# A change to a kernel

A Trainium2 kernel in raw Bass. Each change is traced through the code before it is run; then its result is given, and at the end why.

## The inputs

From the reference program:

~~~python
kernel_name = 'mk_adaln_ffn_d2_seqx_r8_9e7c70'
~~~

The reference program's inputs, by name, type and shape:

~~~text
x: float32 [32, 32, 256]
itok_B_1_198: int32 [32]
itok_B_0_7: int32 [32]
L0_cond_weights: float32 [200, 32, 32]
L0_ffn_ln1_w: float32 [256]
L0_ffn_ln2_w: float32 [256]
L0_ffn_wq: float32 [256, 2048]
L0_ffn_wk: float32 [256, 512]
L0_ffn_wv: float32 [256, 512]
L0_ffn_wo: float32 [2048, 256]
L0_ffn_qnorm_w: float32 [2048]
L0_ffn_knorm_w: float32 [512]
L0_ffn_router_w: float32 [256, 8]
L0_ffn_router_bias: float32 [8]
L0_ffn_wg: float32 [8, 256, 128]
L0_ffn_wu: float32 [8, 256, 128]
L0_ffn_wd: float32 [8, 128, 256]
L1_cond_weights: float32 [8, 32, 32]
L1_ffn_gate_w: float32 [16, 256]
L1_ffn_gate_b: float32 [16]
L1_ffn_w1_shared: float32 [256, 176]
L1_ffn_w2_shared: float32 [176, 256]
L1_ffn_w3_shared: float32 [256, 176]
L1_ffn_w1_routed: float32 [16, 256, 176]
L1_ffn_w2_routed: float32 [16, 176, 256]
L1_ffn_w3_routed: float32 [16, 256, 176]
~~~

## The kernel

This version passes the check below. Parts that the changes do not touch are left out, as marked.

~~~python
import concourse.bass as bass
from concourse import mybir
from contextlib import ExitStack
F32 = mybir.dt.float32
F32R = mybir.dt.float32r
BF16 = mybir.dt.bfloat16
I32 = mybir.dt.int32
U32 = mybir.dt.uint32
ALU = mybir.AluOpType
ACT = mybir.ActivationFunctionType
AX = mybir.AxisListType
P = 128
BANK = 512
def adaln_moe_program(nc, x, idx01, cw0, lnw12, wq, wk, wv, wo, qn_w, kn_w,
# ... lines 15 to 17 left out
    B, C, D = x.shape
    BT = P // C
    T = B // BT
    NT = B * C
    KD = D // P
    DH = 128
    H = wq.shape[1] // DH
    KV = wk.shape[1] // DH
    REP = H // KV
    HALF = 32
    E0 = router_w.shape[1]
    E1 = gate_wT.shape[1]
    HID = w1r.shape[2]
    NR = E1 * HID // P
# ... lines 32 to 35 left out
    SCALE = float(DH) ** -0.5
    QK = H + KV
    NPIECE = (H + 2 * KV) * DH // BANK
# ... lines 39 to 41 left out
    x_v = x.rearrange("(t a) c d -> (a c) t d", a=BT)
    out_v = out.rearrange("(t a) c d -> (a c) t d", a=BT)
    top = ExitStack()
    with top:
        def sb(name, shape, dt=F32, ctx=top):
            return ctx.enter_context(nc.sbuf_tensor(name, shape, dt))
        def sem(name):
            return top.enter_context(nc.semaphore(name))
        bank = [top.enter_context(nc.psum_tensor(f"bank{i}", [P, BANK], F32)) for i in range(4)]
# ... lines 51 to 58 left out
        gbias = sb("gbias", [P, E1])
# ... lines 60 to 65 left out
        gw = sb("gw", [P, KD, E1])
        gw_h = sb("gw_h", [P, KD, E1], F32R)
        gw_l = sb("gw_l", [P, KD, E1], F32R)
        sigT = sb("sigT", [max(E0, E1), NT])
# ... lines 70 to 72 left out
        crows = sb("crows", [P, 2, T, C])
        ph1 = ExitStack()
        wqkv_h = sb("wqkv_h", [P, NPIECE, KD, BANK], F32R, ph1)
        raw = ExitStack()
        wqkv = sb("wqkv", [P, NPIECE, KD, BANK], F32, raw)
        raw.close()
        wqkv_l = sb("wqkv_l", [P, NPIECE, KD, BANK], F32R, ph1)
        wo_h = sb("wo_h", [P, H, D], F32R, ph1)
        raw = ExitStack()
        wo_raw = sb("wo_raw", [P, H, D], F32, raw)
        raw.close()
        wo_l = sb("wo_l", [P, H, D], F32R, ph1)
        wa = sb("wa", [P, QK, DH], F32, ph1)
        wb = sb("wb", [P, QK, 2 * HALF], F32, ph1)
        rot = sb("rot", [P, QK, 2 * HALF], F32, ph1)
        qk = sb("qk", [P, QK, DH], F32, ph1)
        mask = sb("mask", [P, C], F32, ph1)
        cosT = sb("cosT", [P, 2 * HALF], F32, ph1)
        sinT = sb("sinT", [P, 2 * HALF], F32, ph1)
        hn = sb("hn", [P, D], F32, ph1)
        hT_h = sb("hT_h", [P, KD, P], F32R, ph1)
        hT_l = sb("hT_l", [P, KD, P], F32R, ph1)
        junk = sb("junk", [P, 5, BANK], BF16, ph1)
        junkx = sb("junkx", [P, D], BF16, ph1)
        qkss = sb("qkss", [P, 5], F32, ph1)
# ... lines 98 to 109 stand in the diff
        ph0.close()
        oT_l = sb("oT_l", [P, H, BT, C], F32R, ph1)
        ph1.close()
        ph2 = ExitStack()
        wg_s = sb("wg_s", [P, E0, KD, P], F32, ph2)
        wu_s = sb("wu_s", [P, E0, KD, P], F32, ph2)
        wd_s = sb("wd_s", [P, E0, D], F32, ph2)
        w1_s = sb("w1_s", [P, KD, (NR + NS) * P], F32, ph2)
        w3_s = sb("w3_s", [P, KD, (NR + NS) * P], F32, ph2)
        sel0 = sb("sel0", [P, E0, P], BF16, ph2)
        sel1 = sb("sel1", [P, NR + NS, P], BF16, ph2)
        outT = sb("outT", [P, KD, NT], F32, ph2)
        hn2 = outT[:, :, :].rearrange("p k n -> p (k n)").rearrange("p (t d) -> p t d", d=D)
        featT_h = sb("featT_h", [P, KD, NT], F32R, ph2)
        featT_l = sb("featT_l", [P, KD, NT], F32R, ph2)
        w2_s = sb("w2_s", [P, NR + NS, D], F32, ph2)
        combT = sb("combT", [P, NT], BF16, ph2)
        wA_h = [sb(f"wA_h{i}", [P, KD, P], F32R, ph2) for i in range(2)]
        wA_l = [sb(f"wA_l{i}", [P, KD, P], F32R, ph2) for i in range(2)]
        wB_h = [sb(f"wB_h{i}", [P, KD, P], F32R, ph2) for i in range(2)]
        wB_l = [sb(f"wB_l{i}", [P, KD, P], F32R, ph2) for i in range(2)]
        wC_h = [sb(f"wC_h{i}", [P, D], F32R, ph2) for i in range(2)]
        wC_l = [sb(f"wC_l{i}", [P, D], F32R, ph2) for i in range(2)]
        gate_s = sb("gate_s", [P, BANK], F32, ph2)
        prod = sb("prod", [P, 2, BANK], F32, ph2)
# ... lines 135 to 137 left out
        EM = max(E0, E1)
# ... lines 139 to 144 left out
        comb3 = sb("comb3", [P, T, 3 * EM + 2], BF16, ph2)
# ... lines 146 to 158 left out
        s_zero1 = sem("wbd1_zeroed")
        s_wh = sem("piece_high")
        s_wl = sem("piece_low")
        s_wtab = sem("rope_tables")
        s_c0 = sem("cond0_rows")
        s_res = sem("cond0_copied")
        s_ssq = sem("squares_summed")
        s_ms = sem("mean_squares")
        s_rms = sem("rms_ready")
        s_hn = sem("hn_ready")
        s_hT = sem("hT_transposed")
        s_hTh = sem("hT_high")
        s_hTl = sem("hT_low")
        s_k = sem("k_ready")
        s_v = sem("v_ready")
        s_q = sem("q_ready")
        s_kss = sem("k_squares")
        s_qss = sem("q_squares")
        s_kms = sem("k_mean")
        s_qsum = sem("q_squares_summed")
        s_qms = sem("q_mean")
        s_kr = sem("k_rms")
        s_qr = sem("q_rms")
        s_kpost = sem("k_scaled")
# ... lines 183 to 189 stand in the diff
        s_sc = sem("scores_ready")
        s_sm = sem("scores_masked")
        s_mx = sem("scores_max")
        s_sub = sem("scores_less_max")
        s_exp = sem("exp_done")
        s_sum2 = sem("exp_sums")
# ... lines 196 to 202 stand in the diff
        s_ol = sem("oT_low")
        s_wo = sem("wo_done")
        s_x1 = sem("x1_ready")
        s_dve = sem("dve_chain")
        s_pool = sem("pool_chain")
        s_w0 = [sem(f"moe0_w_loaded{i}") for i in range(2)]
        s_w1 = [sem("moe1_w_loaded")]
        s_pad = sem("shared_padding_zeroed")
        s_hn2 = sem("hn2_ready")
        s_x2 = sem("x2_ready")
        s_fT = [sem(f"featT_transposed{i}") for i in range(2)]
        s_fTh = [sem(f"featT_high{i}") for i in range(2)]
        s_fTl = [sem(f"featT_low{i}") for i in range(2)]
        s_rwh = sem("router_w_high")
        s_rwl = sem("router_w_low")
        s_sgT = [sem(f"sigmoid_transposed{i}") for i in range(2)]
        s_lg = [sem(f"logits{i}") for i in range(2)]
        s_sig = [sem(f"sigmoid{i}") for i in range(2)]
        s_cb3 = [sem(f"comb_parts{i}") for i in range(2)]
        s_cbT = [sem(f"combT_transposed{i}") for i in range(2)]
        s_cz = sem("combT_zeroed")
        s_cbc = [sem(f"combT_first_rows_copied{i}") for i in range(2)]
        s_cbd = [sem(f"combT_last_rows_copied{i}") for i in range(2)]
        s_wsh = [sem(f"chunk_wab_high{i}") for i in range(2)]
# ... lines 227 to 247 left out
        X0, X1, X2, X3 = bank
        tr_bank = [X0, X1, X0, qbanks[:, 3, :], X0]
        o_bank = [X0, X1, X2, X3]
# ... lines 251 to 255 left out
        moes = [dict(sems=s_w0, runs=[(0, E0, True)], E=E0, K=TOPK0, sel=sel0),
                dict(sems=s_w1, runs=[(0, NR, False), (NR, NS, True)], E=E1, K=TOPK1, sel=sel1)]
# ... lines 258 to 265 left out
        def _(sp):
            sp.dma_start(idx[:], idx01).then_inc(s_idx, 16)
            sp.dma_start(xin[:, 0, :], x_v[:, 0, :]).then_inc(s_x[0], 16)
            def load_piece(n):
# ... lines 270 to 272 left out
                else:
                    h = (n - NPIECE) * 4
                    sp.dma_start(wo_raw[:, h:h + 4, :],
                                 wo[h * DH:(h + 4) * DH, :].rearrange("(h p) n -> p h n", p=P)).then_inc(s_wst[n], 16)
# ... lines 277 to 300 left out
            for lo, s in ((0, s_w0[0]), (half, s_w0[1])):
                e = slice(lo, lo + half)
# ... lines 303 to 305 left out
            def load_units(src, shr, dst):
                nr = NR * P
                for k in range(KD):
                    sp.dma_start(dst[:, k, 0:nr].rearrange("p (e c) -> p e c", e=E1),
# ... lines 310 to 327 left out
        def _(pe):
            def passes(dst, lh, ll, rh, rl, start, stop):
                pe.matmul(dst, lh, rh, start=start, stop=False)
                pe.matmul(dst, lh, rl, start=False, stop=False)
                return pe.matmul(dst, ll, rh, start=False, stop=stop)
# ... lines 333 to 338 left out
            def columns(dst, n):
                for k in range(KD):
                    last = passes(dst, hT_h[:, k, :], hT_l[:, k, :], wqkv_h[:, n, k, :], wqkv_l[:, n, k, :],
                                  k == 0, k == KD - 1)
                return last
            def rows_T(t):
                pe.wait_ge(s_hn, t + 1)
                for k in range(KD):
                    last = pe.transpose(X2[:, k * P:(k + 1) * P], hn[:, k * P:(k + 1) * P], ident[:])
                last.then_inc(s_hT, 1)
            def heads_T(n):
                for i in range(4):
                    h = H + i if n == 0 else (n - 1) * REP + i
                    last = pe.transpose(tr_bank[n][:, i * P:(i + 1) * P], qk[:, h, :], ident[:])
                last.then_inc(s_tr, 1)
            def scores(g):
                for a in range(BT):
                    u = (g * BT + a) * C
                    last = pe.matmul(X1[:, u:u + C], qT[:, a, g, :, :].rearrange("p r c -> p (r c)"), kT[:, g, a, :],
                                     start=True, stop=True)
                if g == KV - 1:
                    last.then_inc(s_sc, 1)
            def probs_T():
                for g in range(KV):
                    last = pe.transpose(X1[:, g * P:(g + 1) * P],
# ... lines 364 to 371 stand in the diff
                                  oT_l[:, h, :, :].rearrange("p a c -> p (a c)"),
                                  wo_h[:, h, :], wo_l[:, h, :], h == 0, h == H - 1)
                if hi == H:
                    last.then_inc(s_wo, 1)
            def features0(t):
                pe.wait_ge(s_hn2, t + 1)
                if t >= 4:
                    pe.wait_ge(s_fTl[0], t - 3)
                b = qbanks[:, t % 4, 0:KD * P].rearrange("p (k n) -> p k n", k=KD)
                for k in range(KD):
                    last = pe.transpose(b[:, k, :], hn2[:, t, k * P:(k + 1) * P], ident[:])
                last.then_inc(s_fT[0], 1)
            def step(t, par, q=True, mid=True, wo=True, t0=False, end=False):
                if mid and not wo:
                    pe.wait_ge(s_hTl, t + 1)
                    columns(X2[:], 0).then_inc(s_k, 1)
                    pe.wait_ge(s_vc, t)
                    columns(X3[:], 1).then_inc(s_v, 1)
                if mid:
                    pe.wait_ge(s_krot, t)
                    if wo:
                        pe.wait_ge(s_ol, KV * t - 7)
                    heads_T(0)
                    pe.wait_ge(s_qrot, 2 * t - 1)
                    if wo:
                        pe.wait_ge(s_ol, KV * t - 6)
                    heads_T(1)
                if q and (wo or not mid):
                    pe.wait_ge(s_hTl, t + 1)
                    if wo:
                        pe.wait_ge(s_ol, KV * t - 5)
# ... lines 403 to 408 left out
                if q and (wo or not mid):
                    if wo:
                        pe.wait_ge(s_ol, KV * t - 4)
                    if t0:
                        pe.wait_ge(s_wl, 2)
                    columns(X3[:], 1).then_inc(s_v, 1)
# ... lines 415 to 419 left out
                if t0:
                    pe.wait_ge(s_x[1], 16)
                    pe.wait_ge(s_wbd[0], 2 * BT)
                    cond0(1, T // 2)
                    pe.wait_ge(s_wbd[0], 3 * BT)
# ... lines 425 to 435 left out
                    heads_T(4)
                    scores(1)
                if q and (wo or not mid):
                    q_columns(1, 2)
                if mid:
                    pe.wait_ge(s_trA, 2 * t)
                    scores(2)
                    pe.wait_ge(s_trD, 3 * t)
                    scores(3)
                if q:
                    q_columns(0 if mid and not wo else 2, 4)
                    pe.wait_ge(s_kpost, t + 1)
                    rows_T(t + 1)
                if wo:
                    if q:
                        pe.wait_ge(s_vc, t + 1)
                    pe.wait_ge(s_ol, KV * t - 4)
                    output(0, FRONT)
                if end:
                    for i in range(4):
                        features0(i)
                if mid:
                    pe.wait_ge(s_p, t)
                    probs_T()
# ... lines 460 to 466 stand in the diff
                        pe.wait_ge(s_hTl, t + 2)
                    values(2, 1 - par)
                    if wo:
                        pe.wait_ge(s_x1, t - 1)
                    else:
                        pe.wait_ge(s_vc, t + 1)
                    values(3, 1 - par)
            pe.wait_ge(s_x[0], 16)
            pe.wait_ge(s_wbd[0], BT)
            cond0(0, 1)
            pe.wait_ge(s_cst, 16 * 2)
            rows_T(0)
            step(0, 0, mid=False, wo=False, t0=True)
            step(1, 1, wo=False)
            pe.wait_ge(s_wl, NPIECE + NWO)
            with pe.Fori(1, T // 2) as i:
                step(2 * i, 0)
                step(2 * i + 1, 1)
            step(T, 0, q=False, end=True)
            def features1(t):
                pe.wait_ge(s_x2, t + 1)
                if t >= 4:
                    pe.wait_ge(s_fTl[1], t - 3)
                b = qbanks[:, t % 4, 0:KD * P].rearrange("p (k n) -> p k n", k=KD)
# ... lines 491 to 494 left out
            def logits(m, hf):
                E, w_h, w_l = [(E0, rw_h, rw_l), (E1, gw_h, gw_l)][m]
                pe.wait_ge(s_fTl[m], (hf + 1) * T // 2)
                r = slice(hf * BANK, (hf + 1) * BANK)
                for k in range(KD):
                    last = passes([bV, bP][hf][0:E, :], w_h[:, k, :], w_l[:, k, :],
# ... lines 501 to 509 left out
            def weight_rows(m, E):
                pe.wait_ge(s_cb3[m], 1)
                n = 3 * E + 2 * m
                for t in range(T):
                    cb = qbanks[:, t // 4, :].bitcast(BF16)
                    last = pe.transpose(cb[0:n, (t % 4) * P:(t % 4 + 1) * P], comb3[:, t, 0:n], identb[:])
                    if t % 4 == 3:
                        last.then_inc(s_cbT[m], 1)
            def mixture(m):
                sel, E = moes[m]["sel"], moes[m]["E"]
                def down(q, n, start, stop):
# ... lines 521 to 524 left out
                    for d in range(KD):
                        cs = slice(d * P, (d + 1) * P)
                        last = passes(qbanks[:, d * NH + hf, :], wC_h[j][:, cs], wC_l[j][:, cs],
# ... lines 528 to 539 left out
                def half_product(b, w_h, w_l, hf):
                    r = slice(hf * BANK, (hf + 1) * BANK)
                    for k in range(KD):
                        last = passes(b[:], w_h[:, k, :], w_l[:, k, :], featT_h[:, k, r], featT_l[:, k, r],
                                      k == 0, k == KD - 1)
                    return last
                def weights(q, n, first):
                    if not (first and n < 2):
                        pe.wait_ge(s_act[m], 4 * q + n - 1)
                    r = slice(n % 2 * BANK, (n % 2 + 1) * BANK)
# ... lines 550 to 597 left out
            pe.wait_ge(s_ol, KV * T - 1)
            logits(0, 0)
            pe.wait_ge(s_ol, KV * T)
# ... lines 601 to 606 left out
            pe.wait_ge(s_wbd[1], BT)
# ... lines 608 to 618 left out
        def _(act_e):
            act_e.dma_start(rowno[:], c_rowno).then_inc(s_idx, 16)
            def piece_high(n):
                act_e.wait_ge(s_wst[n], 16)
                if n < NPIECE:
                    nc.scalar.activation(wqkv_h[:, n, :, :], wqkv[:, n, :, :], ACT.Copy).then_inc(s_wh, 1)
                else:
                    r = slice(4 * (n - NPIECE), 4 * (n - NPIECE) + 4)
                    nc.scalar.activation(wo_h[:, r, :], wo_raw[:, r, :], ACT.Copy).then_inc(s_wh, 1)
            def squares0(lo, hi):
                for t in range(lo, hi):
                    act_e.wait_ge(s_res, t + 1)
                    if t:
                        act_e.wait_ge(s_ssq, t)
                    nc.scalar.activation(junkx[:], x1[:, t, :], ACT.Square,
                                         accum_out=ssq[:, t:t + 1]).then_inc(s_ssq, 1)
            def heads_copy(t, n):
                act_e.wait_ge(s_tr, NTR * t - 4 + n)
                nc.scalar.activation(qT[:, :, n - 1, :, :].rearrange("p a r c -> p r a c"),
                                     tr_bank[n][:, :].rearrange("p (r a c) -> p r a c", r=REP, a=BT),
                                     ACT.Copy).then_inc(s_trA, 1)
            def rows_high(t):
                act_e.wait_ge(s_hT, t + 1)
                for k in range(KD):
                    last = nc.scalar.activation(hT_h[:, k, :], X2[:, k * P:(k + 1) * P], ACT.Copy,
                                                scale=lnw[:, 0, k:k + 1])
                last.then_inc(s_hTh, 1)
            def q_squares(t, n, mid):
                act_e.wait_ge(s_q, 4 * t + n + 1)
                if mid and n == 0:
                    act_e.wait_ge(s_qsum, t)
                nc.scalar.activation(junk[:, n, :], qbanks[:, n, :], ACT.Square,
                                     accum_out=qkss[:, n:n + 1]).then_inc(s_qss, 1)
            def kv(t, par, mid):
                act_e.wait_ge(s_k, t + 1)
                if mid:
# ... lines 655 to 661 stand in the diff
                r = slice(t * P, (t + 1) * P)
                if m == 0:
                    for k in range(KD):
                        last = nc.scalar.activation(featT_h[:, k, r], b[:, k, :], ACT.Copy,
                                                    scale=lnw[:, 1, k:k + 1])
                    last.then_inc(s_fTh[m], 1)
                else:
                    nc.scalar.activation(featT_h[:, :, r], b, ACT.Copy).then_inc(s_fTh[m], 1)
            def step(t, par, q=True, mid=True, wo=True, t0=False, end=False):
                if mid and not wo:
                    kv(t, par, mid)
                if mid:
                    heads_copy(t, 1)
                if q and (wo or not mid):
                    kv(t, par, mid)
                if t0:
                    squares0(1, T // 2)
                    piece_high(3)
                    squares0(T // 2, T)
                    piece_high(4)
                    piece_high(5)
                if mid:
                    heads_copy(t, 3)
                if q and (wo or not mid):
                    for n in range(3):
                        q_squares(t, n, mid)
                if mid:
                    act_e.wait_ge(s_sub, t)
                    nc.scalar.activation(prob[:, :, :], sm[:, :, :], ACT.Exp, scale=SCALE).then_inc(s_exp, 1)
                if end:
                    for i in range(4):
                        features_high(0, i)
                if q:
                    for n in range(0 if mid and not wo else 3, 4):
                        q_squares(t, n, mid)
                    rows_high(t + 1)
                if mid:
# ... lines 699 to 706 stand in the diff
                                             o_bank[g][:, :].rearrange("p (a r c) -> p r a c", a=BT, c=C),
                                             ACT.Copy).then_inc(s_oh, 1)
                if wo:
                    act_e.wait_ge(s_x1, t - 1)
                    act_e.wait_ge(s_ssq, t + T - 2)
                    u = bass.ds(t - 2, 1)
                    nc.scalar.activation(junkx[:], x1[:, u, :].rearrange("p a d -> p (a d)"),
                                         ACT.Square, accum_out=ssq[:, u]).then_inc(s_ssq, 1)
            piece_high(0)
            piece_high(1)
            squares0(0, 1)
            act_e.wait_ge(s_cst, 16 * 2)
            rows_high(0)
            piece_high(2)
# ... lines 721 to 727 stand in the diff
                step(2 * i, 0)
                step(2 * i + 1, 1)
            act_e.wait_ge(s_cst2, 16 * 5)
            nc.scalar.activation(rw_h[:], rw[:], ACT.Copy).then_inc(s_rwh, 1)
            nc.scalar.activation(gw_h[:], gw[:], ACT.Copy).then_inc(s_rwh, 1)
            step(T, 0, q=False, end=True)
            def sigmoid(m, hf):
                E = moes[m]["E"]
                act_e.wait_ge(s_lg[m], hf + 1)
                nc.scalar.activation(sigT[0:E, hf * BANK:(hf + 1) * BANK], [bV, bP][hf][0:E, :],
                                     ACT.Sigmoid).then_inc(s_sig[m], 1)
            def comb_copy(m, E):
                n = 3 * E + 2 * m
                act_e.wait_ge(s_cz, 1)
                act_e.wait_ge(s_cbT[m], 1)
                nc.scalar.activation(combT[0:n, 0:BANK], qbanks[0:n, 0, :].bitcast(BF16)[:, 0:BANK],
                                     ACT.Copy).then_inc(s_cbc[m], 1)
            def split_ab(m, c, j, later):
                if later:
                    act_e.wait_ge(s_U[m], 2 * c - 2)
                    act_e.wait_ge(s_wsl[m], c - 1)
                wa_s, wb_s, _ = chunk_weights(m, c)
                nc.scalar.activation(wA_h[j][:], wa_s, ACT.Copy)
                nc.scalar.activation(wB_h[j][:], wb_s, ACT.Copy).then_inc(s_wsh[m], 1)
            def run_mixture(m):
                q_all = sum(n for _, n, _ in moes[m]["runs"]) // 2
                def split_c(c, j, later):
# ... lines 755 to 757 left out
                    nc.scalar.activation(wC_h[j][:], chunk_weights(m, c)[2], ACT.Copy).then_inc(s_wch[m], 1)
                def high(q, n, later):
# ... lines 760 to 762 left out
                    nc.scalar.activation(act_h[:, n, :], act[:, n % 2, :], ACT.Copy).then_inc(s_ah[m], 1)
                def pair(q, first, second, gated, more):
                    for n in range(4):
# ... lines 766 to 771 left out
                        nc.scalar.activation(gate_s[:], bT[:], ACT.Silu if gated else ACT.Copy).then_inc(s_fst[m], 1)
# ... lines 773 to 812 left out
                for i in range(2):
                    act_e.wait_ge(s_D[m], 4 * q_all - 1 + i)
                    nc.scalar.activation(outT[:, 0, i * BANK:(i + 1) * BANK], qbanks[:, i, :],
                                         ACT.Copy).then_inc(s_mx0[m][i], 1)
# ... lines 817 to 824 left out
            nc.scalar.activation(junkx[:], x1[:, T - 1, :], ACT.Square,
                                 accum_out=ssq[:, T - 1:T]).then_inc(s_ssq, 1)
            features_high(0, T - 1)
            run_mixture(0)
            for t in range(T):
                features_high(1, t)
                if t == 5:
                    sigmoid(1, 0)
            run_mixture(1)
        @block.gpsimd
        def _(pool):
            nc.gpsimd.memset(mhalf[:], -0.5).then_inc(s_zero, 1)
            nc.gpsimd.memset(wbd0[:], 0.0).then_inc(s_zero, 1)
            nc.gpsimd.memset(x1[:, T, :], 0.0).then_inc(s_zero, 1)
            nc.gpsimd.memset(rms[:, T:T + 1], 0.0).then_inc(s_zero, 1)
            def gather(m, t, s):
                nc.gpsimd.indirect_dma_start(
                    crows[:, m, t, :], None, [cw0, cw1][m].rearrange("s c d -> (s c) d"),
                    bass.IndirectOffsetOnAxis(ap=cidx[:, m, t:t + 1].bitcast(U32), axis=0),
                ).then_inc(s, 16)
            pool.wait_ge(s_cidx, 1)
            gather(0, 0, s_crow[0])
            for t in range(1, 4):
                gather(0, t, s_crow[1])
            pool.wait_ge(s_ms, 1)
# ... lines 850 to 856 stand in the diff
                nc.gpsimd.tensor_tensor(wA_l[j][:], wa_s, wA_h[j][:].bitcast(F32), ALU.subtract)
                nc.gpsimd.tensor_tensor(wB_l[j][:], wb_s, wB_h[j][:].bitcast(F32),
                                        ALU.subtract).then_inc(s_wsl[m], 1)
            def root(lo, hi):
                pool.wait_ge(s_ms, 3 + max(0, lo - (T - 3)))
                nc.gpsimd.tensor_tensor(rms[:, lo:hi], rms[:, lo:hi], mhalf[:, lo:hi], ALU.pow).then_inc(s_rms, 1)
            def sum_rows(lo, hi):
                pool.wait_ge(s_x1, hi)
                for t in range(lo, hi):
                    nc.gpsimd.tensor_tensor(xin[:, t, :], xin[:, t, :], x1[:, t, :], ALU.add).then_inc(s_xs, 1)
            def step(t, par, q=True, mid=True, k=True, end=False):
                if q and k:
                    pool.wait_ge(s_kms, t + 1)
                    nc.gpsimd.tensor_tensor(qkr[:, 1:2], qkr[:, 1:2], mhalf[:, 0:1], ALU.pow).then_inc(s_kr, 1)
                    pool.wait_ge(s_kpost, t + 1)
                    nc.gpsimd.tensor_tensor(qk[:, H:QK, 0:2 * HALF], qk[:, H:QK, 0:2 * HALF], rot[:, H:QK, :],
                                            ALU.add).then_inc(s_krot, 1)
                if end:
                    root(0, T - 2)
                if mid:
                    pool.wait_ge(s_mx, t)
                    nc.gpsimd.tensor_tensor(sm[:], sm[:], smax[:].unsqueeze(2).broadcast_to([P, KV * BT, C]),
                                            ALU.subtract).then_inc(s_sub, 1)
                if mid:
                    pool.wait_ge(s_sum, t)
                    nc.gpsimd.tensor_tensor(prob[:], prob[:], psm[:].unsqueeze(2).broadcast_to([P, KV * BT, C]),
# ... lines 883 to 886 left out
                if q:
                    for i in range(2):
                        r = slice(i * H // 2, (i + 1) * H // 2)
# ... lines 890 to 918 left out
            def run_mixture(m):
                q_all = sum(n for _, n, _ in moes[m]["runs"]) // 2
                def split_c(c, j):
                    pool.wait_ge(s_wch[m], c + 1)
                    nc.gpsimd.tensor_tensor(wC_l[j][:], chunk_weights(m, c)[2], wC_h[j][:].bitcast(F32),
                                            ALU.subtract).then_inc(s_wcl[m], 1)
                def low(q, n):
                    pool.wait_ge(s_ah[m], 4 * q + n + 1)
                    nc.gpsimd.tensor_tensor(act_l[:, n, :], act[:, n % 2, :], act_h[:, n, :].bitcast(F32),
                                            ALU.subtract).then_inc(s_al[m], 1)
# ... lines 929 to 956 left out
        def _(dve):
            chain = [0]
            def then(ins):
                chain[0] += 1
                ins.then_inc(s_dve, 1)
                dve.wait_ge(s_dve, chain[0])
            V = nc.vector
            dve.wait_ge(s_idx, 16 * 2)
            V.tensor_scalar(cidx[:], idx[:], float(C), rowno[:, 0:1], ALU.mult, ALU.add).then_inc(s_cidx, 1)
            def piece_low(n):
                dve.wait_ge(s_wh, n + 1)
                if n < NPIECE:
                    V.tensor_tensor(wqkv_l[:, n, :, :], wqkv[:, n, :, :], wqkv_h[:, n, :, :].bitcast(F32),
                                    ALU.subtract).then_inc(s_wl, 1)
                else:
                    r = slice(4 * (n - NPIECE), 4 * (n - NPIECE) + 4)
                    V.tensor_tensor(wo_l[:, r, :], wo_raw[:, r, :], wo_h[:, r, :].bitcast(F32),
                                    ALU.subtract).then_inc(s_wl, 1)
            def place(m, wbd, lo, hi):
                for a in range(BT):
                    r = slice(a * C, (a + 1) * C)
# ... lines 978 to 992 left out
            def tables(h0, h1):
# ... lines 994 to 997 left out
                then(last)
                then(V.tensor_tensor(wa[:, h0:h1, 0:2 * HALF], wa[:, h0:h1, 0:2 * HALF],
                                     cosT[:, :].unsqueeze(1).broadcast_to([P, h1 - h0, 2 * HALF]), ALU.mult))
            def scaled_heads(r, src, h0, h1):
                V.scalar_tensor_tensor(qk[:, h0:h1, :].rearrange("p h d -> p (h d)"), src, r,
                                       wa[:, h0:h1, :].rearrange("p h d -> p (h d)"), ALU.mult, ALU.mult)
                sv = src.rearrange("p (h d) -> p h d", d=DH)
# ... lines 1005 to 1008 left out
            def heads_copy(t, n):
# ... lines 1010 to 1012 left out
                else:
                    V.tensor_copy(qT[:, :, n - 1, :, :].rearrange("p a r c -> p r a c"),
                                  tr_bank[n][:, :].rearrange("p (r a c) -> p r a c", r=REP, a=BT)).then_inc(s_trD, 1)
            def rows_low(t):
                dve.wait_ge(s_hTh, t + 1)
                for k in range(KD):
                    last = V.scalar_tensor_tensor(hT_l[:, k, :], X2[:, k * P:(k + 1) * P], lnw[:, 0, k:k + 1],
                                                  hT_h[:, k, :].bitcast(F32), ALU.mult, ALU.subtract)
# ... lines 1021 to 1023 left out
                V.tensor_scalar(rms[:, lo:hi], ssq[:, lo:hi], 1.0 / D, EPS, ALU.mult, ALU.add).then_inc(s_ms, 1)
            def scaled_rows(lo, hi):
                dve.wait_ge(s_rms, 3 + max(0, lo - (T - 3)))
                for t in range(lo, hi):
                    V.tensor_scalar(hn2[:, t, :], x1[:, t, :], rms[:, t:t + 1], None, ALU.mult).then_inc(s_hn2, 1)
            def features_low(m, t):
                dve.wait_ge(s_fTh[m], t + 1)
                b = qbanks[:, t % 4, 0:KD * P].rearrange("p (k n) -> p k n", k=KD)
                r = slice(t * P, (t + 1) * P)
                if m == 0:
                    for k in range(KD):
                        last = V.scalar_tensor_tensor(featT_l[:, k, r], b[:, k, :], lnw[:, 1, k:k + 1],
                                                      featT_h[:, k, r].bitcast(F32), ALU.mult, ALU.subtract)
                    last.then_inc(s_fTl[m], 1)
                else:
                    V.tensor_tensor(featT_l[:, :, r], b, featT_h[:, :, r].bitcast(F32),
                                    ALU.subtract).then_inc(s_fTl[m], 1)
            def step(t, par, q=True, mid=True, wo=True, t0=False, end=False):
                if mid:
                    heads_copy(t, 0)
                if q:
                    dve.wait_ge(s_kss, t + 1)
                    V.tensor_scalar(qkr[:, 1:2], qkss[:, 4:5], 1.0 / (KV * DH), EPS, ALU.mult, ALU.add).then_inc(s_kms, 1)
                if mid:
                    heads_copy(t, 2)
# ... lines 1049 to 1054 stand in the diff
                    heads_copy(t, 4)
                if mid and not wo:
                    piece_low(NPIECE + 1)
                if end:
                    mean_squares(0, T - 2)
                if t0:
                    rows0(1, T // 2)
                    dve.wait_ge(s_crow[2], 16 * (T - T // 2))
                    place(0, wbd0, T // 2, T)
                    piece_low(2)
                    rows0(T // 2, T)
                    piece_low(3)
                    dve.wait_ge(s_ssq, T)
                    V.tensor_scalar(rms[:, 1:T], ssq[:, 1:T], 1.0 / D, EPS, ALU.mult, ALU.add).then_inc(s_ms, 1)
                    piece_low(4)
                    dve.wait_ge(s_rms, 2)
                if q:
                    dve.wait_ge(s_hT, t + 1)
                    u = bass.ds(t + 1, 1)
                    V.tensor_scalar(hn[:], x1[:, u, :].rearrange("p a d -> p (a d)"), rms[:, u], None,
                                    ALU.mult).then_inc(s_hn, 1)
                if t0:
                    piece_low(5)
                    dve.wait_ge(s_tab[1], 16 * 2)
                    tables(0, H)
                if mid:
                    dve.wait_ge(s_sc, t)
                    V.tensor_tensor(sm[:], X1[:, :].rearrange("p (u c) -> p u c", c=C),
                                    mask[:].unsqueeze(1).broadcast_to([P, KV * BT, C]), ALU.add).then_inc(s_sm, 1)
                    dve.wait_ge(s_sm, t)
                    V.tensor_reduce(smax[:], sm[:], AX.X, ALU.max).then_inc(s_mx, 1)
                    if end:
                        scaled_rows(0, T - 2)
                    if not wo:
                        piece_low(NPIECE + 2)
                    dve.wait_ge(s_exp, t)
                    V.tensor_reduce(psm[:], prob[:], AX.X, ALU.add).then_inc(s_sum2, 1)
                    dve.wait_ge(s_sum2, t)
                    V.reciprocal(psm[:], psm[:]).then_inc(s_sum, 1)
                    if end:
                        for i in range(4):
                            features_low(0, i)
                    if not wo:
                        piece_low(NPIECE + 3)
                if q:
                    dve.wait_ge(s_qss, 4 * t + 4)
                    V.tensor_reduce(qkr[:, 2:3], qkss[:, 0:4], AX.X, ALU.add).then_inc(s_qsum, 1)
                    dve.wait_ge(s_qsum, t + 1)
                    V.tensor_scalar(qkr[:, 0:1], qkr[:, 2:3], 1.0 / (H * DH), EPS, ALU.mult, ALU.add).then_inc(s_qms, 1)
# ... lines 1104 to 1109 stand in the diff
                    V.tensor_tensor(u, u, X3[:, 0:D], ALU.add).then_inc(s_x1, 1)
                if q:
                    scaled_heads(qkr[:, 0:1], qv[:, 2 * BANK:], H // 2, H).then_inc(s_qpost, 1)
                if mid:
                    for g in range(KV):
                        dve.wait_ge(s_oh, KV * t - 3 + g)
                        h = slice(g * REP, (g + 1) * REP)
                        V.tensor_tensor(oT_l[:, h, :, :], o_bank[g][:, :].rearrange("p (a r c) -> p r a c", a=BT, c=C),
                                        oT_h[:, h, :, :].bitcast(F32), ALU.subtract).then_inc(s_ol, 1)
            rows_low(0)
            dve.wait_ge(s_crow[1], 16 * 3)
            place(0, wbd0, 1, T // 2)
# ... lines 1122 to 1127 stand in the diff
                step(2 * i + 1, 1)
            dve.wait_ge(s_rwh, 2)
            V.tensor_tensor(rw_l[:], rw[:], rw_h[:].bitcast(F32), ALU.subtract).then_inc(s_rwl, 1)
            V.tensor_tensor(gw_l[:], gw[:], gw_h[:].bitcast(F32), ALU.subtract).then_inc(s_rwl, 1)
            step(T, 0, q=False, end=True)
            def first_product(m):
                dve.wait_ge(s_fst[m], 1)
                dve.wait_ge(s_U[m], 1)
                V.tensor_tensor(prod[:, 0, :], gate_s[:], bK[:], ALU.mult).then_inc(s_prd[m], 1)
            def router(m, E, K, bias):
                def v3(z):
                    return z[:, 0:T * E].rearrange("p (t e) -> p t e", e=E)
                def row(z):
                    return z.unsqueeze(2).broadcast_to([P, T, E])
                if m == 1:
                    first_product(m)
                dve.wait_ge(s_sgT[m], 1)
                if m == 0:
                    V.tensor_copy(v3(sig), v3(bV))
                then(V.tensor_tensor(v3(score), v3(bV), bias[:].unsqueeze(1).broadcast_to([P, T, E]), ALU.add))
                for t in range(T):
                    last = V.max(top8[:, t, :], score[:, t * E:(t + 1) * E])
                then(last)
                then(V.memset(top8[:, :, K:8], NONE))
                for t in range(T):
                    e = slice(t * E, (t + 1) * E)
                    last = V.match_replace(rest[:, e], top8[:, t, :], score[:, e], NONE)
                then(last)
                if m == 0:
                    first_product(m)
                then(V.tensor_tensor(v3(comb), v3(score), v3(rest), ALU.not_equal))
                then(V.tensor_tensor(v3(comb), v3(comb), v3(score if m else sig), ALU.mult))
                then(V.tensor_reduce(total[:], v3(comb), AX.X, ALU.add))
                then(V.reciprocal(total[:], total[:]))
                then(V.tensor_tensor(v3(comb), v3(comb), row(total[:]), ALU.mult))
                then(V.tensor_copy(comb3[:, :, 0:E], v3(comb)))
                then(V.tensor_tensor(v3(comb), v3(comb), comb3[:, :, 0:E], ALU.subtract))
                then(V.tensor_copy(comb3[:, :, E:2 * E], v3(comb)))
                V.tensor_tensor(comb3[:, :, 2 * E:3 * E], v3(comb), comb3[:, :, E:2 * E],
                                ALU.subtract).then_inc(s_cb3[m], 1)
# ... lines 1168 to 1182 left out
                        if gated:
                            dve.wait_ge(s_prd[m], s + 1)
                        else:
                            dve.wait_ge(s_sil[m], s + 1)
                        if not (first and n < 2):
                            dve.wait_ge(s_al[m], s - 1)
                        V.tensor_tensor(act[:, n % 2, :], prod[:, 0 if gated else 1, :], [bV, bP][n % 2][:],
                                        ALU.mult).then_inc(s_act[m], 1)
                pair(0, True, moes[m]["runs"][0][2])
                for lo, n, gated in moes[m]["runs"]:
                    lo, hi = max(lo // 2, 1), (lo + n) // 2
                    if hi - lo > 1:
                        with dve.Fori(lo, hi) as q:
                            pair(q, False, gated)
                    else:
                        pair(lo, False, gated)
                if m == 0:
                    dve.wait_ge(s_zero1, 1)
                    dve.wait_ge(s_crow1, 16 * T)
                    place(1, wbd1, 0, T)
                for i in range(2):
                    dve.wait_ge(s_D[m], 4 * q_all - 1 + i)
                    V.tensor_copy(outT[:, 1, i * BANK:(i + 1) * BANK], qbanks[:, 2 + i, :]).then_inc(s_mx0[m][i], 1)
            mean_squares(T - 2, T - 1)
# ... lines 1207 to 1218 stand in the diff
            def second_rows(t):
                dve.wait_ge(s_bk[0], t + 1)
                V.tensor_tensor(x1[:, t, :], xin[:, t, :], back_bank(t), ALU.add).then_inc(s_x2, 1)
            second_rows(0)
            second_rows(1)
            for t in range(T):
                if t + 2 < T:
                    second_rows(t + 2)
                features_low(1, t)
            router(1, E1, TOPK1, gbias)
            run_mixture(1)
            for t in range(T):
                dve.wait_ge(s_bk[1], t + 1)
                V.tensor_tensor(xin[:, t, :], x1[:, t, :], back_bank(t), ALU.add).then_inc(s_fin, 1)
_INS = ["x", "indices", "L0_cond_weights", "ln_w", "L0_ffn_wq",
        "L0_ffn_wk", "L0_ffn_wv", "L0_ffn_wo", "L0_ffn_qnorm_w", "L0_ffn_knorm_w", "L0_ffn_router_w",
        "L0_ffn_router_bias", "L0_ffn_wg", "L0_ffn_wu", "L0_ffn_wd", "L1_cond_weights", "L1_ffn_gate_w",
        "L1_ffn_gate_b", "L1_ffn_w1_shared", "L1_ffn_w2_shared", "L1_ffn_w3_shared", "L1_ffn_w1_routed",
        "L1_ffn_w2_routed", "L1_ffn_w3_routed"]
def shape_constants():
    import numpy as np
    one = 0x3F80
    p = np.arange(128)
    pos = (p % 32).astype(np.float32)
# ... lines 1243 to 1281 left out
~~~

## The check

Each version is built for the chip and then run in the instruction-level simulator with its race detector on. The run must end, and the outputs must be finite and agree with the reference within bounds. A version can fail by a data race, a semaphore race, a deadlock, NaN or inf, wrong values, a read of memory that it has not written, or a refusal by the build. The simulator fills memory that was never written with NaN and refuses most reads of bytes that still belong to an earlier tile.

## Change 1, to the kernel above

~~~diff
--- before.py
+++ after.py
@@ -98,12 +98,14 @@
         qkr = sb("qkr", [P, 3], F32, ph1)
         qT = sb("qT", [P, BT, KV, REP, C], F32, ph1)
         kT = sb("kT", [P, KV, BT, C], F32, ph1)
-        v = [sb(f"v{i}", [P, KV * DH], F32, ph1) for i in range(2)]
+        v_h = [sb(f"v_h{i}", [P, KV * DH], F32R, ph1) for i in range(2)]
+        v_l = [sb(f"v_l{i}", [P, KV * DH], F32R, ph1) for i in range(2)]
         sm = sb("sm", [P, KV * BT, C], F32, ph1)
         smax = sb("smax", [P, KV * BT], F32, ph1)
         prob = sb("prob", [P, KV * BT, C], F32, ph1)
         psm = sb("psm", [P, KV * BT], F32, ph1)
-        pT = sb("pT", [P, KV, BT, P], F32, ph1)
+        pT_h = sb("pT_h", [P, KV, BT, P], F32R, ph1)
+        pT_l = sb("pT_l", [P, KV, BT, P], F32R, ph1)
         oT_h = sb("oT_h", [P, H, BT, C], F32R, ph1)
         ph0 = ExitStack()
         wbd0 = sb("wbd0", [P, T, P], F32, ph0)
@@ -183,7 +185,8 @@
         s_qpost = sem("q_scaled")
         s_krot = sem("k_rotated")
         s_qrot = sem("q_rotated")
-        s_vc = sem("v_copied")
+        s_vh = sem("v_high")
+        s_vc = sem("v_split")
         s_tr = sem("qk_transposed")
         s_trA = sem("qT_even_copied")
         s_trD = sem("kT_qT_odd_copied")
@@ -196,7 +199,8 @@
         s_sum = sem("exp_sums_inverted")
         s_p = sem("probs_ready")
         s_pT = sem("pT_transposed")
-        s_pTA = sem("pT_placed")
+        s_pTh = sem("pT_high")
+        s_pTl = sem("pT_low")
         s_pTz = sem("pT_zeroed")
         s_o = sem("oT_ready")
         s_oh = sem("oT_high")
@@ -364,8 +368,9 @@
                                         prob[:, g * BT:(g + 1) * BT, :].rearrange("p a c -> p (a c)"), ident[:])
                 last.then_inc(s_pT, 1)
             def values(g, par):
-                pe.matmul(o_bank[g][:], v[par][:, g * DH:(g + 1) * DH], pT[:, g, :, :].rearrange("p a n -> p (a n)"),
-                          start=True, stop=True).then_inc(s_o, 1)
+                passes(o_bank[g][:], v_h[par][:, g * DH:(g + 1) * DH], v_l[par][:, g * DH:(g + 1) * DH],
+                       pT_h[:, g, :, :].rearrange("p a n -> p (a n)"), pT_l[:, g, :, :].rearrange("p a n -> p (a n)"),
+                       True, True).then_inc(s_o, 1)
             def output(lo, hi):
                 for h in range(lo, hi):
                     last = passes(X3[:, 0:D], oT_h[:, h, :, :].rearrange("p a c -> p (a c)"),
@@ -460,7 +465,7 @@
                 if wo:
                     output(FRONT, H)
                 if mid:
-                    pe.wait_ge(s_pTA, t)
+                    pe.wait_ge(s_pTl, t)
                     values(0, 1 - par)
                     values(1, 1 - par)
                     if q:
@@ -655,7 +660,7 @@
                     act_e.wait_ge(s_kms, t)
                 nc.scalar.activation(junk[:, 4, :], X2[:], ACT.Square, accum_out=qkss[:, 4:5]).then_inc(s_kss, 1)
                 act_e.wait_ge(s_v, t + 1)
-                nc.scalar.activation(v[par][:], X3[:], ACT.Copy).then_inc(s_vc, 1)
+                nc.scalar.activation(v_h[par][:], X3[:], ACT.Copy).then_inc(s_vh, 1)
             def features_high(m, t):
                 act_e.wait_ge(s_fT[m], t + 1)
                 b = qbanks[:, t % 4, 0:KD * P].rearrange("p (k n) -> p k n", k=KD)
@@ -699,8 +704,8 @@
                     act_e.wait_ge(s_pT, t)
                     for a in range(BT):
                         r = slice(a * C, (a + 1) * C)
-                        last = nc.scalar.activation(pT[r, :, a, :], X1[r, :].rearrange("p (g n) -> p g n", g=KV), ACT.Copy)
-                    last.then_inc(s_pTA, 1)
+                        nc.scalar.activation(pT_h[r, :, a, :], X1[r, :].rearrange("p (g n) -> p g n", g=KV),
+                                             ACT.Copy).then_inc(s_pTh, 1)
                     for g in range(KV):
                         act_e.wait_ge(s_o, KV * t - 3 + g)
                         nc.scalar.activation(oT_h[:, g * REP:(g + 1) * REP, :, :],
@@ -721,7 +726,7 @@
             step(0, 0, mid=False, wo=False, t0=True)
             for n in range(NPIECE, NPIECE + NWO):
                 piece_high(n)
-            act_e.wait_ge(s_pTz, 1)
+            act_e.wait_ge(s_pTz, 2)
             step(1, 1, wo=False)
             act_e.wait_ge(s_ms, 2)
             with act_e.Fori(1, T // 2) as i:
@@ -850,7 +855,8 @@
             nc.gpsimd.tensor_tensor(rms[:, 0:1], rms[:, 0:1], mhalf[:, 0:1], ALU.pow).then_inc(s_rms, 1)
             for t in range(4, T):
                 gather(0, t, s_crow[2])
-            nc.gpsimd.memset(pT[:], 0.0).then_inc(s_pTz, 1)
+            nc.gpsimd.memset(pT_h[:].bitcast(F32), 0.0).then_inc(s_pTz, 1)
+            nc.gpsimd.memset(pT_l[:].bitcast(F32), 0.0).then_inc(s_pTz, 1)
             def split_ab(m, c, j):
                 pool.wait_ge(s_wsh[m], c + 1)
                 wa_s, wb_s, _ = chunk_weights(m, c)
@@ -1049,6 +1055,8 @@
                 if q:
                     dve.wait_ge(s_kr, t + 1)
                     scaled_heads(qkr[:, 1:2], X2[:], H, QK).then_inc(s_kpost, 1)
+                    dve.wait_ge(s_vh, t + 1)
+                    V.tensor_tensor(v_l[par][:], X3[:], v_h[par][:].bitcast(F32), ALU.subtract).then_inc(s_vc, 1)
                 if mid and not wo:
                     piece_low(NPIECE)
                 if mid:
@@ -1104,6 +1112,13 @@
                     rows_low(t + 1)
                     dve.wait_ge(s_qr, t + 1)
                     scaled_heads(qkr[:, 0:1], qv[:, 0:2 * BANK], 0, H // 2).then_inc(s_qpost, 1)
+                if mid:
+                    for a in range(BT):
+                        r = slice(a * C, (a + 1) * C)
+                        dve.wait_ge(s_pTh, BT * t - 3 + a)
+                        last = V.tensor_tensor(pT_l[r, :, a, :], X1[r, :].rearrange("p (g n) -> p g n", g=KV),
+                                               pT_h[r, :, a, :].bitcast(F32), ALU.subtract)
+                    last.then_inc(s_pTl, 1)
                 if wo:
                     dve.wait_ge(s_wo, t - 1)
                     u = x1[:, bass.ds(t - 2, 1), :].rearrange("p a d -> p (a d)")
@@ -1122,6 +1137,7 @@
             dve.wait_ge(s_tab[0], 16 * 3)
             tables(H, QK)
             step(0, 0, mid=False, wo=False, t0=True)
+            dve.wait_ge(s_pTz, 2)
             step(1, 1, wo=False)
             with dve.Fori(1, T // 2) as i:
                 step(2 * i, 0)
@@ -1207,12 +1223,12 @@
             scaled_rows(T - 2, T - 1)
             for t in range(4, T - 1):
                 features_low(0, t)
-            then(V.memset(comb3[:, :, 3 * E1:3 * E1 + 2], 1.0))
             dve.wait_ge(s_wo, T)
             V.tensor_tensor(x1[:, T - 1, :], x1[:, T - 1, :], X3[:, 0:D], ALU.add).then_inc(s_x1, 1)
             mean_squares(T - 1, T)
             scaled_rows(T - 1, T)
             features_low(0, T - 1)
+            then(V.memset(comb3[:, :, 3 * E1:3 * E1 + 2], 1.0))
             router(0, E0, TOPK0, rbias)
             run_mixture(0)
             dve.wait_ge(s_xs, T)
~~~

### Trace

1. The hunks, in order.
 - Buffers: `v[2]` becomes `v_h[2]`, `v_l[2]`; `pT` becomes `pT_h`, `pT_l`, all F32R in ph1.
 - Semaphores: `s_vh`, `s_pTh`, `s_pTl` are new, `s_pTA` goes, and `s_vc` changes its producer.
 - PE: `values` becomes three `passes`, and its gate becomes `s_pTl`.
 - ACT: `kv` writes `v_h` from X3 and increments `s_vh`. The pT copies write `pT_h` from X1 with one `s_pTh` each. The zero wait becomes 2.
 - Pool: two memsets through `.bitcast(F32)`.
 - DVE: `v_l` from X3 after the k `scaled_heads`; `pT_l` from X1 after the first q `scaled_heads`; a wait `s_pTz` 2 before step 1; the `comb3` memset moves behind `s_wo` T.

2. Sizes. The printed shapes suggest C=32, BT=4, KV=4, REP=4, H=16, D=256, KD=2, T=8 (`% 32`, five transpose banks, two halves of NT, `(R a c)` filling a 512 bank). `v` grows from 4 to 8 KiB and `pT` from 8 to 16 KiB. In KiB, ph1 is wqkv 48, wo 32, wa/wb/rot/qk 30, small tables, hn and hT about 4, junk 5.5, qT 8, kT 2, v 8, sm and prob 4, pT 16, oT 16: about 173. Top level holds x1 9, xin 8, wbd1 4, sigT 4, crows 2 and small tables. That leaves room under about 208, though the left-out top-level lines prevent an exact total.

3. `v` path. ACT: `act_e.wait_ge(s_v, t + 1)`, copy, `s_vh`. DVE: `dve.wait_ge(s_vh, t + 1)`, subtract, `s_vc`. At t=0 the values are 1 and 1, at t=4 both 5, at t=7 both 8. Step T has q=False, so neither engine runs it. `par` is the same argument on both engines, and `values` reads `1 - par`, the previous row's buffer. Operands: one PSUM input, one SBUF input, F32R output to SBUF, the same form as `oT_l`.

4. Can ACT and DVE collide on X3? DVE starts only after the ACT read completed. PE next writes X3 in `columns(X3[:], 1)` at step 1 behind `s_vc` 1, in `output(0, FRONT)` behind `s_vc` t+1, or in step 1's `values(3)` behind `s_vc` t+1. The increment now sits on the later reader, so each of these waits covers both reads. At step T no v is produced, so no wait is owed.

5. Does the new DVE wait in `step` make a cycle? In step 0, `s_v` needs `pe.wait_ge(s_wl, 2)`. DVE's step calls `piece_low(2)` and up only, so pieces 0 and 1 can only be called in left-out lines ahead of `step`; the already existing `s_kss` wait likewise needs the k columns. In step 1 PE does both column products before `heads_T(0)`. In a middle step PE issues `columns(X3[:], 1)` before `heads_T(4)`, and DVE has passed copies 0 and 2. Its `heads_copy(t, 4)` follows the wait, but X3's columns do not depend on that copy. ACT runs `kv` before `heads_copy(t, 3)`. No cycle is printed.

6. Reuse of `v_h`, `v_l`. Row t's buffer was last read by `values` in step t-1. ACT passed every `s_o` of that step before step t, and DVE writes `v_l` after `s_vh`. DVE's old read of `v_h` came before `s_vc`; PE's later X3 writes and `s_o` carry that order back to ACT. Closed.

7. pT path, at t=1: ACT increments `s_pTh` to 1, 2, 3, 4. DVE waits `BT * t - 3 + a` = 1, 2, 3, 4. At t=4: 13 to 16; at t=8: 29 to 32. There is one producer engine, and ACT is strict FIFO, so value n stands for copy n.

8. While DVE reads X1 rows of block a, ACT may be reading block a+1 of the same bank. Is that a PSUM collision? With C=32, each block is exactly one quadrant (0-31, 32-63, 64-95, 96-127). The Trainium skill on PSUM says that collisions are per bank and quadrant, and that two engines on different quadrants of a bank ran clean. Block a itself is read by DVE only after ACT's copy of it completed. This closes on the per-copy `then_inc(s_pTh, 1)`.

9. PE's next X1 write is `values(1, ...)`, behind `pe.wait_ge(s_pTl, t)`. `s_pTl` is incremented by the last of four DVE subtracts on the strict-FIFO queue, each following its own ACT copy. The following step's `scores` come later still. DVE's write of `pT_l` at t+1 follows its `s_oh` waits of step t, which ACT raises after `s_o`. ACT's rewrite of `pT_h` follows `s_o`, which follows `s_pTl`, thus DVE's read too.

10. Cycle through the new pT wait? DVE's prior waits are `s_hTh` (ACT `rows_high`, ahead of its pT copies) and `s_qr`. PE reaches `probs_T` behind `s_p`, fed by sums DVE finished earlier. The x1 add, waiting on `s_wo`, comes after `pT_l`; `output(FRONT, H)` is issued before PE's `s_pTl` wait, and `values(3)` waits `s_x1` t-1 after it. At T the order is the same without q. It runs forward.

11. Zeros: the off-diagonal blocks of both pT tensors are read by PE and written only by Pool. ACT and DVE both wait `s_pTz` 2, which both memsets must have met. PE reaches them through `s_pTl`. The bitcast covers the same bytes, 0.0 being exact in either dtype. Whether the builder objects to an F32 writer of an F32R matmul operand is not settled by printed lines; the Trainium skill does not say.

12. Arithmetic: `passes` gives hh, hl and lh with start on the first and stop on the last: one group per bank, 512 columns. The dropped low-by-low term is tiny.

13. The shift of ph1. Everything from sm up moves by 4 KiB, and oT by 12 KiB, under fixed ph2 addresses. Which early ph2 writes now meet live data? `hn2` and featT are written in step T before pT and v are finished with. They are three contiguous 8 KiB buffers; the old layout had to hold them clear of live wo, v and pT, which points to the area of wa through kT, not moved. wA/wC splits on ACT come after ACT's last `s_o`, when v and pT are dead. oT stays live until `s_wo` T.

14. comb3 lies some 43 KiB beyond w2_s, so it plausibly falls into the new oT range. Its memset now follows `dve.wait_ge(s_wo, T)`, and the router's writes do as well. Relative to `router(0)` and `router(1)` the memset keeps its place, and the `then` count is a running one. `act_h`, `act_l` and the router scratch are written after the router or mixture has begun. The exact offsets and the waits of the w2_s loads are left out.

15. Weighing: no printed access fails. The riskiest new one is DVE reading X1 beside ACT, closed by quadrant separation and the `s_pTh` counts; the `s_vc` move onto DVE closes X3. The residue is the bitcast memset and overlays in left-out lines. The forecast is that the version passes.

Verdict before the run: it passes the check (chance of passing: 80 in 100).

### Result

The version passed the check.

## Why change 1 passed

A near version failed with a data race:

~~~text
RaceCondition: Single-core race (core 0)
WRITE(comb3) without proper synchronization with prior op READ(oT_l) which is PE instruction #1119, but this WRITE is only synchronized with PE instructions through #1098.
Prior Instruction I-856 :  PE Matmult out=[dt.float32@bank3_set:[[512, 128], [1, 256]]] in=[dt.float32r@wo_h_set+2560:[[4096, 128], [1, 256]], dt.float32r@oT_l_set+1280:[[2048, 128], [1, 128]]] start_tensor_calc=False stop_tensor_calc=False tile_size=(128, 128) tile_position=(0, 0) 
Current Instruction I-3038 : DVE Memset out=[dt.bfloat16@comb3_set+48:[[400, 128], [50, 8], [1, 2]]] mode=Const constant=16256  update:S[dve_chain]++1
~~~

From that version to this one:

~~~diff
--- before.py
+++ after.py
@@ -1224,5 +1224,4 @@
             for t in range(4, T - 1):
                 features_low(0, t)
-            then(V.memset(comb3[:, :, 3 * E1:3 * E1 + 2], 1.0))
             dve.wait_ge(s_wo, T)
             V.tensor_tensor(x1[:, T - 1, :], x1[:, T - 1, :], X3[:, 0:D], ALU.add).then_inc(s_x1, 1)
@@ -1230,4 +1229,5 @@
             scaled_rows(T - 1, T)
             features_low(0, T - 1)
+            then(V.memset(comb3[:, :, 3 * E1:3 * E1 + 2], 1.0))
             router(0, E0, TOPK0, rbias)
             run_mixture(0)
~~~

The easiest place to break is the storage that the larger attention buffers push upward. Splitting `v` and `pT` adds 4 KiB and 8 KiB below `oT_l` in ph1, while ph2 reuses the same addresses after `ph1.close()`. `comb3` therefore shares bytes with `oT_l`, as the message names.

In the near version the memset of `comb3[:, :, 3 * E1:3 * E1 + 2]` stood before `dve.wait_ge(s_wo, T)`. Nothing ordered it after PE's read of `oT_l`: offsets `oT_l_set+1280` and `wo_h_set+2560` are both h = 10 (1280/128, 2560/256), writing `bank3`, which is X3. DVE had proof of PE only through #1098, and the read is #1119.

Here the memset follows `dve.wait_ge(s_wo, T)`. In `output`, `s_wo` is incremented on the last matmul, when `hi == H`, so the wait covers h = 10. The router's `comb3` writes come later still. Before the change the memset stood in the early place too; `oT_l` likely lay lower, clear of `comb3`, but the full layout is not printed.

The rule comes from the message and the code: an overlay write must be ordered, here by a wait, after another engine's last read of the bytes it overwrites. Elsewhere, `s_vc` now sits on the later X3 reader, and the per-block `s_pTh` waits keep ACT and DVE in different quadrants of X1.

On a chip. No chip run of this version is shown, and a pass in the simulator leaves that open.

The trace in hindsight. The forecast was right. Step 14 decided it: the memset "now follows `dve.wait_ge(s_wo, T)`", and the near version's message confirms that `comb3` overlaps `oT_l`. The recounted waits hold: 1 to 4, 13 to 16 and 29 to 32 for `s_pTh`, and T = 8 matches `[50, 8]` in the message. The pass settles for the checker the bitcast doubt of step 11 and the space doubt of step 2. Step 13's placement of `hn2` and featT, and step 14's "some 43 KiB beyond w2_s", rested on left-out lines; so did the timing of the wA and wC splits in step 13. No second fault was named.

To carry over. When a change enlarges buffers in a region that later buffers reuse, recheck the first write of each later buffer against the last reader of whatever it now overlays. An early constant memset counts as such a write.
